# A change to a kernel

A Trainium2 kernel in raw Bass for eight cores. Each change is traced through the code before it is run; then its result is given, and at the end why.

## The inputs

From the reference program:

~~~python
kernel_name = 'mk_conv_seq_d1_conv_nchw256_fca91c'
_drawn_inputs = setup_inputs
def setup_inputs(seed: int = 0):
    np.random.seed(seed)
    _w = jnp.asarray
    def _rec_inputs():
        import jax
        import jax.numpy as jnp
        _gk = jax.random.key(seed)
        x = -0.0002091 + 1 * jax.random.normal(jax.random.fold_in(_gk, 1), (32, 256, 56, 56), jnp.float32)
        return x
    x = _rec_inputs()
    def _L0_conv_setup():
        import jax, jax.numpy as jnp
        import numpy as np
        N, C, H, W = (32, 256, 56, 56)
        COUT = 256
        E = 4
        D = 64
        EPS = 1e-05
        def _batchnorm(x, scale, bias):
            m = jnp.mean(x, axis=(0, 2, 3), keepdims=True)
            v = jnp.var(x, axis=(0, 2, 3), keepdims=True)
            xn = (x - m) * jax.lax.rsqrt(v + EPS)
            return xn * scale[None, :, None, None] + bias[None, :, None, None]
        key = jax.random.key(seed)
        ks = jax.random.split(key, 8)
        x = jax.random.normal(ks[0], (N, C, H, W), dtype=jnp.float32)
        dw_w = jax.random.normal(ks[1], (C, 1, 3, 3), dtype=jnp.float32) * 0.1
        bn1_scale = jnp.ones((C,), jnp.float32)
        bn1_bias = jnp.zeros((C,), jnp.float32)
        proj_w = jax.random.normal(ks[2], (D, C), dtype=jnp.float32) * 0.05
        proj_b = jnp.zeros((D,), jnp.float32)
        prototypes = jax.random.normal(ks[3], (E, D), dtype=jnp.float32) * 0.02
        gamma = jnp.array(1.0, jnp.float32)
        expert_w = jax.random.normal(ks[4], (E, COUT, C), dtype=jnp.float32) * 0.05
        bn2_scale = jnp.ones((COUT,), jnp.float32)
        bn2_bias = jnp.zeros((COUT,), jnp.float32)
        return {'x': x, 'dw_w': dw_w, 'bn1_scale': bn1_scale, 'bn1_bias': bn1_bias, 'proj_w': proj_w, 'proj_b': proj_b, 'prototypes': prototypes, 'gamma': gamma, 'expert_w': expert_w, 'bn2_scale': bn2_scale, 'bn2_bias': bn2_bias}
    _L0_conv_all = _L0_conv_setup()
    _L0_conv_in = {k: v for k, v in _L0_conv_all.items() if k in ('dw_w', 'bn1_scale', 'bn1_bias', 'proj_w', 'proj_b', 'prototypes', 'gamma', 'expert_w', 'bn2_scale', 'bn2_bias', )}
    del _L0_conv_all
    return {
        "x": x,
        "L0_conv_dw_w": _L0_conv_in["dw_w"],
        "L0_conv_bn1_scale": _L0_conv_in["bn1_scale"],
        "L0_conv_bn1_bias": _L0_conv_in["bn1_bias"],
        "L0_conv_proj_w": _L0_conv_in["proj_w"],
        "L0_conv_proj_b": _L0_conv_in["proj_b"],
        "L0_conv_prototypes": _L0_conv_in["prototypes"],
        "L0_conv_gamma": _L0_conv_in["gamma"],
        "L0_conv_expert_w": _L0_conv_in["expert_w"],
        "L0_conv_bn2_scale": _L0_conv_in["bn2_scale"],
        "L0_conv_bn2_bias": _L0_conv_in["bn2_bias"],
    }
def setup_inputs(seed=0):
    import zlib
    import numpy as np
    out = dict(_drawn_inputs(seed))
    spreads = {'L0_conv_bn1_scale': (1.0, 0.2),
     'L0_conv_bn1_bias': (0.0, 0.1),
     'L0_conv_proj_b': (0.0, 0.676),
     'L0_conv_bn2_scale': (1.0, 0.2),
     'L0_conv_bn2_bias': (0.0, 0.1)}
    factors = {}
    for name, (base, spread) in spreads.items():
        noise = np.random.default_rng([zlib.crc32(name.encode()), seed]).standard_normal(out[name].shape)
        drawn = base * np.exp(spread * noise) if base else spread * noise
        out[name] = jnp.asarray(drawn.astype(out[name].dtype))
    for name, factor in factors.items():
        out[name] = (out[name] * factor).astype(out[name].dtype)
    return out
~~~

## The kernel

This version passes the check below. Parts that the changes do not touch are left out, as marked.

~~~python
from contextlib import ExitStack
import numpy as np
import concourse.bass as bass
from concourse import mybir
fp32 = mybir.dt.float32
bf16 = mybir.dt.bfloat16
ALU = mybir.AluOpType
ACT = mybir.ActivationFunctionType
AX = mybir.AxisListType
N, C, H, W = 32, 256, 56, 56
E, D, COUT = 4, 64, 256
EPS = 1e-5
CORES = 8
OWN = COUT // CORES
P = 128
G = C // P
PIX = N * H * W
TAPS = 9
SIDE = 8
POS = SIDE * SIDE
HALO = 2
GRID = H // SIDE
GRID_ROW = GRID * N
COLS = GRID * GRID_ROW
DOWN = COLS - GRID_ROW
SUB = COLS // 4
PAIRS = C // 2
X_SLOTS, STAGE_SLOTS = 4, 4
BANK = 512
TOP = [(r, c) for c in reversed(range(SIDE)) for r in range(HALO)]
LEFT = [(r, c) for c in range(HALO) for r in range(HALO, SIDE)]
INNER = [(r, c) for r in range(HALO, SIDE) for c in range(HALO, SIDE)]
QUAD = P // 4
BASE = TOP + LEFT + INNER
SOURCE = BASE[:QUAD]
BELOW_AT, BASE_AT, BESIDE_AT = 0, QUAD, 3 * QUAD
CORNER_FROM, CORNER_AT, CORNER_STEP = len(TOP) - 4, QUAD // 2, 4
UNUSED = (-1, -1)
WINDOW = [(r + SIDE, c) for r, c in TOP] + [UNUSED] * (QUAD - CORNER_AT) + BASE + [(r, c + SIDE) for r, c in SOURCE]
for _i, (_r, _c) in enumerate(TOP[CORNER_FROM:]):
    WINDOW[CORNER_AT + _i * CORNER_STEP] = (_r + SIDE, _c + SIDE)
LAST_ROW = slice(BELOW_AT, BELOW_AT + len(TOP), 2)
LAST_COL = slice(SOURCE.index((0, 0)), SOURCE.index((SIDE - 1, 0)) + 1)
CORNER_LAST_ROW = slice(WINDOW.index((SIDE, SIDE + 1)), QUAD, 2 * CORNER_STEP)
CORNER_LAST_COL = slice(WINDOW.index((SIDE, SIDE)), QUAD, CORNER_STEP)
LAST_COL_ROWS = [r for r, c in SOURCE[LAST_COL]] + [r for r, c in WINDOW[CORNER_LAST_COL]]
_USED = [w for w in WINDOW if w != UNUSED and max(w) < SIDE + HALO]
assert len(WINDOW) == P and BELOW_AT + len(TOP) == CORNER_AT and len(BASE) == POS
assert set(_USED) == {(r, c) for r in range(SIDE + HALO) for c in range(SIDE + HALO)} and len(_USED) == len(set(_USED))
assert WINDOW[LAST_ROW] == [(SIDE, c) for c in reversed(range(SIDE))] and all(c == 0 for r, c in SOURCE[LAST_COL])
assert WINDOW[CORNER_LAST_ROW] == [(SIDE, SIDE + 1), (SIDE, SIDE)] and all(c == SIDE for r, c in WINDOW[CORNER_LAST_COL])
TERMS = 3
ROW_GROUPS = 4
GROUP_ROWS = TERMS * TAPS
PLACE = POS // ROW_GROUPS * P
BLOCK_PAIRS = 8
BLOCK_CH = 2 * BLOCK_PAIRS
BLOCKS = PAIRS // BLOCK_PAIRS
AT_ONCE = 16
PARTS = POS // AT_ONCE
OF_GROUP = AT_ONCE // ROW_GROUPS
PART_COLS = OF_GROUP * BLOCK_CH
AHEAD = 2
PART_PAIRS = [i for i in range(BLOCK_PAIRS) if i % 3][:PARTS]
PREPARE_AT = 4
KEPT = 192
KEPT_FIRST = 88
SENT = COLS - KEPT
ALL_TILES = PIX // P
SENT_TILES = POS * SENT // P
TILES = 8
TILES_OF = [2, 6] + [TILES] * (SENT_TILES // TILES - 1)
SENT_UNITS = len(TILES_OF)
TILES_OF += [TILES] * ((ALL_TILES - SENT_TILES) // TILES)
TILE_FROM = [sum(TILES_OF[:u]) for u in range(len(TILES_OF) + 1)]
UNITS = len(TILES_OF)
CV_SLOTS = 3
EXPERT_COLS = E * OWN
COLUMNS = EXPERT_COLS + D + E
TILE_AT = BANK // 2
FLUSHES = 16
FLUSH_PAIRS = PAIRS // FLUSHES
BLOCK_ENDS = [33, 65, 86, 95, UNITS]
MEASURED_PER_UNIT = 4
PIECES = 16
PIECE_TILES = ALL_TILES // PIECES
PIECE = PIECE_TILES * OWN
R_SLOTS, RING_SLOTS, LATE_SLOTS = 5, 4, 5
OWN_AT = [2 * FLUSHES + 8 * (i + 1) for i in range(R_SLOTS)]
X_PLACES = R_SLOTS + RING_SLOTS + LATE_SLOTS
PE_PIECES = (2, 4, 6, 9, 11, 14)
OTHER_PIECES = [i for i in range(PIECES) if i not in PE_PIECES]
SCALE_ORDER = [0, 2, 1, 4, 3, 6, 5, 9, 7, 8, 11, 10, 14, 12, 13, 15]
BANK_TILES = [13, 12, 12, 12]
TERM_AT = 32
TAPS_SIZE = 2 * BLOCK_CH * POS
X_SIZE = X_SLOTS * 2 * COLS
EDGE_SIZE = X_SLOTS * 2 * GRID_ROW
KEPT_SIZE = KEPT_FIRST * KEPT
PROD_SIZE = TILES * (EXPERT_COLS + D)
MIXED = ALL_TILES * OWN
LATE_AT = PROD_SIZE + MIXED
KEPT_AT = TAPS_SIZE + X_SIZE + EDGE_SIZE + PLACE // 2
ARENA = max(KEPT_AT + KEPT_SIZE, LATE_AT + LATE_SLOTS * PIECE)
RING = STAGE_SLOTS * COLS
RESID_KEPT = (PAIRS - KEPT_FIRST) * KEPT
assert CV_SLOTS * G * TILES * P <= RING and RING_SLOTS * PIECE <= RING and RESID_KEPT + STAGE_SLOTS * 24 <= R_SLOTS * PIECE
assert sum(BANK_TILES) == PIECE_TILES and max(BANK_TILES) * OWN <= BANK and PAIRS % FLUSHES == KEPT_FIRST % FLUSH_PAIRS == 0
assert TILE_FROM[-1] == ALL_TILES and SENT_TILES * P == POS * SENT
def build(nc, x, x_last_row, x_last_col, taps, term_masks, taps_place, bn1s, bn1b, proj, projT, projb, protoT, gamma,
          experts, bn2s, bn2b, x_own, out):
    conv = nc.dram_tensor("conv_scratch", (PAIRS, G * POS, SENT), fp32, kind="Internal").ap()
    conv_kept_dram = nc.dram_tensor("conv_of_last_columns", (PAIRS, G * POS, KEPT), fp32, kind="Internal").ap()
# ... lines 114 to 117 left out
    with ctx:
        def sb(name, shape, dt=fp32):
            return ctx.enter_context(nc.sbuf_tensor(name, shape, dt))
        def sem(name):
            return ctx.enter_context(nc.semaphore(name))
        arena = sb("taps_x_kept_then_mixture", [P, ARENA])
        taps_at = arena[:, 0:TAPS_SIZE].rearrange("p (b c o) -> p b c o", b=2, o=POS)
        x_all = arena[:, TAPS_SIZE:TAPS_SIZE + X_SIZE]
        x_ring = x_all.rearrange("p (s h q) -> p s h q", s=X_SLOTS, h=2)
        x_rows = x_all.rearrange("p (s y q) -> p s y q", s=X_SLOTS, q=GRID_ROW)
        EDGE_AT = TAPS_SIZE + X_SIZE
        edge = arena[0:QUAD, EDGE_AT:EDGE_AT + EDGE_SIZE].rearrange("p (s y n) -> p s y n", s=X_SLOTS, n=N)
        place = arena[:, EDGE_AT + EDGE_SIZE:KEPT_AT].bitcast(bf16).rearrange("p (i k) -> p i k", k=P)
        kept_first = arena[:, KEPT_AT:KEPT_AT + KEPT_SIZE].rearrange("p (c q) -> p c q", q=KEPT)
        mixed = arena[:, PROD_SIZE:LATE_AT]
        mixture = mixed.rearrange("p (t o) -> p t o", o=OWN)
        SQ_AT = TILES * EXPERT_COLS
        prod = arena[:, 0:SQ_AT].rearrange("p (t e o) -> p t e o", t=TILES, e=E)
        squares = arena[:, SQ_AT:PROD_SIZE].rearrange("p (t d) -> p t d", d=D)
# ... lines 137 to 142 left out
        def kept_columns(first, count=1):
            where, at = (kept_first, first) if first < KEPT_FIRST else (kept_second, first - KEPT_FIRST)
            return where[:, at:at + count]
        def x_res(i):
            slot = i % X_PLACES
            where, at = (resid, slot) if slot < R_SLOTS else (ring, slot - R_SLOTS)
            if slot >= R_SLOTS + RING_SLOTS:
                where, at = arena[:, LATE_AT:ARENA], slot - R_SLOTS - RING_SLOTS
            return where[:, at * PIECE:(at + 1) * PIECE].rearrange("p (t o) -> p t o", o=OWN)
# ... lines 152 to 171 left out
        constant = sb("constant_of_distance", [P, E])
# ... lines 173 to 197 left out
        psum = [ctx.enter_context(nc.psum_tensor(f"psum{i}", [P, 4 * BANK], fp32)) for i in range(2)]
        def unit_psum(u):
            return psum[u % 2][:, 0:TILES_OF[u] * TILE_AT].rearrange("p (t c) -> p t c", c=TILE_AT)
        def part_with(p):
            block, i = p // BLOCK_PAIRS + 1, p % BLOCK_PAIRS
            return (block, PART_PAIRS.index(i)) if block < BLOCKS and i in PART_PAIRS else None
        def parts_by(p):
            return sum(part_with(q) is not None for q in range(p + 1))
        def part_places(block, part):
            return taps_at[:, block % 2, :, AT_ONCE * part:AT_ONCE * (part + 1)].rearrange("p c (g i) -> p c g i", g=ROW_GROUPS)
        def part_psum(half, at):
            return (psum[half].rearrange("p (g q) -> p g q", q=BANK)[:, :, at:at + PART_COLS]
                    .rearrange("p g (i c) -> p c g i", i=OF_GROUP))
        place_in, taps_in, params_in = sem("place_loaded"), sem("taps_loaded"), sem("params_loaded")
        terms_ready = sem("tap_terms_ready")
        fold_ready, folded, fold_copied = sem("fold_ready"), sem("folded"), sem("fold_copied")
        placed, placed_act, placed_dve = sem("placed"), sem("placed_kept_by_act"), sem("placed_kept_by_dve")
        x_in = [sem(f"x_loaded{i}") for i in range(X_SLOTS)]
        cleared, cleared_pool, below_copied = sem("outside_cleared"), sem("outside_cleared_by_pool"), sem("below_copied")
        below_copied_pool = sem("below_copied_by_pool")
        beside_copied, edge_copied = sem("beside_copied"), sem("edge_copied")
        conv_done, conv_kept, conv_measured = sem("conv_done"), sem("conv_kept"), sem("conv_measured")
        conv_out = [sem(f"conv_stored{i}") for i in range(STAGE_SLOTS)]
        aggregated, averages, centred = sem("aggregated"), sem("averages"), sem("centred")
        var_ready, root_ready, norm_ready = sem("var_ready"), sem("root_ready"), sem("norm_ready")
        step_done = sem("vector_step_done")
        cv_in = [sem(f"conv_loaded{i}") for i in range(CV_SLOTS)]
        y_ready, unit_done, squared = sem("y_ready"), sem("unit_done"), sem("squared")
        summed_q, beyond_ready, exp_ready, gated = sem("q_summed"), sem("beyond_ready"), sem("exp_ready"), sem("gated")
        kept_copied, kept_out = sem("kept_copied"), sem("kept_stored")
        x_res_in = [sem(f"x_own_loaded{i}") for i in range(X_PLACES)]
        shifted, scaled, summed, out_ready = sem("x_shifted"), sem("mixture_scaled"), sem("summed"), sem("out_ready")
        ident_cleared, ident_ready, pe_summed, shift_ready = sem("identity_cleared"), sem("identity_ready"), sem("summed_by_pe"), sem("shift_terms_ready")
        out_stored = sem("out_stored")
        N_PARAMS = 10
        X_LOADS = 16 * 7
        def load_halo(queue, p):
            s, across = p % X_SLOTS, len(TOP) // 2
            for h in range(2):
                queue.dma_start(x_rows[CORNER_AT:QUAD:CORNER_STEP, s, h * GRID:(h + 1) * GRID - 1, 0:GRID_ROW - N],
                             x[p, CORNER_FROM:len(TOP), h].rearrange("o (y q) -> o y q", q=GRID_ROW)[:, 1:, N:]
                             ).then_inc(x_in[s], 16)
            queue.dma_start(x_ring[CORNER_LAST_ROW, s, :, DOWN:COLS - N], x_last_row[p, across - 2:across, :, N:]).then_inc(x_in[s], 16)
            queue.dma_start(x_rows[CORNER_LAST_COL, s, :, GRID_ROW - N:], x_last_col[p, SIDE:]).then_inc(x_in[s], 16)
            queue.dma_start(x_ring[LAST_ROW, s, :, DOWN:], x_last_row[p]).then_inc(x_in[s], 16)
            queue.dma_start(edge[LAST_COL, s], x_last_col[p, 0:SIDE]).then_inc(x_in[s], 16)
        block = ctx.enter_context(nc.Block())
        @block.sync
        def _(sp):
            def load_patch(p):
                sp.dma_start(x_ring[BASE_AT:BESIDE_AT, p % X_SLOTS], x[p]).then_inc(x_in[p % X_SLOTS], 16)
            sp.dma_start(tap_rows, taps).then_inc(taps_in, 16)
            sp.dma_start(masks[:, :], term_masks).then_inc(taps_in, 16)
            load_patch(0)
            sp.dma_start(place, taps_place).then_inc(place_in, 16)
            for p in range(1, X_SLOTS):
                load_patch(p)
            for p in range(X_SLOTS):
                if p < X_SLOTS // 2:
                    sp.wait_ge(cleared, p + 1)
                else:
                    sp.wait_ge(cleared_pool, p + 1 - X_SLOTS // 2)
                load_halo(sp, p)
            with nc.allow_non_contiguous_dma(reason="small parameters, once"):
                sp.dma_start(proj_rows[:, :], proj).then_inc(params_in, 16)
                sp.dma_start(proto_d[:, :], protoT).then_inc(params_in, 16)
                sp.dma_start(proj_bias[:, :], projb.rearrange("(p a) -> p a", a=1)).then_inc(params_in, 16)
                sp.dma_start(gam[:, 0:1], gamma.partition_broadcast(P)).then_inc(params_in, 16)
                sp.dma_start(weights[:, :, 0:EXPERT_COLS], experts.rearrange("(g p) n -> p g n", g=G)).then_inc(params_in, 16)
# ... lines 267 to 270 left out
                for i, v in enumerate((bn2s, bn2b)):
                    sp.dma_start(bn2[:, i, :], v.partition_broadcast(P)).then_inc(params_in, 16)
            for p in range(PAIRS):
                if p + X_SLOTS < PAIRS:
                    sp.wait_ge(conv_done, p + 1)
                    load_patch(p + X_SLOTS)
                sp.wait_ge(conv_kept, p + 1)
                sp.dma_start(conv[p], stage[:, p % STAGE_SLOTS, 0:SENT]).then_inc(conv_out[p % STAGE_SLOTS], 16)
            for stored in conv_out:
                sp.wait_ge(stored, 16 * (PAIRS // STAGE_SLOTS))
            sp.wait_ge(conv_measured, PAIRS)
            sp.wait_ge(kept_copied, PAIRS)
            def load_conv(u):
                pixels, first = (conv_pixels, 0) if u < SENT_UNITS else (kept_pixels, SENT_TILES)
                sp.dma_start(y[:, u % CV_SLOTS, :, 0:TILES_OF[u] * P],
                             pixels[:, :, (TILE_FROM[u] - first) * P:(TILE_FROM[u + 1] - first) * P]
                             ).then_inc(cv_in[u % CV_SLOTS], 16)
            def load_own(i):
                sp.dma_start(x_res(i), x_own[:, i * PIECE:(i + 1) * PIECE].rearrange("p (t o) -> p t o", o=OWN)
                             ).then_inc(x_res_in[i % X_PLACES], 16)
# ... lines 291 to 317 left out
        def _(pe):
            pe.wait_ge(place_in, 16)
            pe.wait_ge(terms_ready, 1)
            def place_part(block, part, half, at):
                for i in range(AT_ONCE):
                    i, group = divmod(i, ROW_GROUPS)
                    rows, to = slice(32 * group, 32 * group + GROUP_ROWS), group * BANK + at + i * BLOCK_CH
                    done = nc.tensor.matmul(psum[half][:, to:to + BLOCK_CH], place[rows, OF_GROUP * part + i, :],
                                            tap_terms[rows, block * BLOCK_CH:(block + 1) * BLOCK_CH], start=True, stop=True)
                return done
            for part in range(PARTS):
                half, i = divmod(part, PARTS // 2)
                done = place_part(0, part, half, i * PART_COLS)
                if i == PARTS // 2 - 1:
                    done.then_inc(placed, 1)
            pe.wait_ge(placed_act, PARTS // 2)
            pe.wait_ge(placed_dve, PARTS // 2)
            for p in range(PAIRS):
                s, block = p % X_SLOTS, p // BLOCK_PAIRS
                if p >= 2:
                    pe.wait_ge(conv_kept, p - 1)
                    if part_with(p - 2):
                        pe.wait_ge(placed_act, PARTS // 2 + parts_by(p - 2))
                if p % BLOCK_PAIRS == 0:
                    pe.wait_ge(placed_act, PARTS // 2 + parts_by(p - 1))
                pe.wait_ge(below_copied, p + 1)
                pe.wait_ge(below_copied_pool, p + 1)
                pe.wait_ge(beside_copied, p + 1)
                pe.wait_ge(edge_copied, p + 1)
                for j in range(COLS // SUB):
                    for h in range(2):
                        done = nc.tensor.matmul(psum[p % 2][h * POS:(h + 1) * POS, j * BANK:j * BANK + SUB],
                                                taps_at[:, block % 2, 2 * (p % BLOCK_PAIRS) + h, :],
                                                x_ring[:, s, h, j * SUB:(j + 1) * SUB], start=True, stop=True)
                if part_with(p):
                    done = place_part(*part_with(p), p % 2, SUB)
                done.then_inc(conv_done, 1)
            pe.wait_ge(conv_kept, PAIRS)
            pe.wait_ge(fold_ready, 1)
            fold = psum[1][:, 3 * BANK:4 * BANK]
            for g in range(G):
                nc.tensor.matmul(fold[:, g * E:(g + 1) * E], proj_rows[:, g * P:(g + 1) * P], linear[:, :],
                                 start=True, stop=True)
            nc.tensor.matmul(fold[:, G * E:(G + 1) * E], ones[:, :], from_bias_sq[:, :],
                             start=True, stop=True).then_inc(folded, 1)
            pe.wait_ge(aggregated, PAIRS)
            nc.tensor.matmul(psum[0][:, 0:PAIRS], half_mean[:, :], mv1[:, :, 0], start=True, stop=True).then_inc(averages, 1)
            nc.tensor.matmul(psum[1][:, 0:G], mv1[:, :, 0], half_col[:, :], start=True, stop=True)
            pe.wait_ge(centred, 1)
            nc.tensor.matmul(psum[1][:, BANK:BANK + G], spread[:, :], half_col[:, :], start=True, stop=True).then_inc(averages, 1)
            pe.wait_ge(fold_copied, 1)
            for u in range(UNITS):
                pe.wait_ge(y_ready, G * (u + 1))
                if u >= 2:
                    pe.wait_ge(gated, u - 1)
                for t in range(TILES_OF[u]):
                    for g in range(G):
                        done = nc.tensor.matmul(unit_psum(u)[:, t, 0:COLUMNS], y[:, u % CV_SLOTS, g, t * P:(t + 1) * P],
                                                weights[:, g, :], start=g == 0, stop=g == G - 1)
                done.then_inc(unit_done, 1)
            pe.wait_ge(aggregated, PAIRS + 1)
            nc.tensor.matmul(psum[0][:, 0:OWN], all_mean[:, :], mv2[:, :, 0], start=True, stop=True).then_inc(averages, 1)
            pe.wait_ge(centred, 2)
            nc.tensor.matmul(psum[1][:, 0:OWN], all_mean[:, :], spread2[:, :], start=True, stop=True).then_inc(averages, 1)
            pe.wait_ge(ident_ready, 1)
            for k, i in enumerate(PE_PIECES):
                pe.wait_ge(x_res_in[i % X_PLACES], 16 * (i // X_PLACES + 1))
                pe.wait_ge(scaled, SCALE_ORDER.index(i) + 1)
                pe.wait_ge(shift_ready, 1)
                if k >= 2:
                    pe.wait_ge(out_ready, PE_PIECES[k - 2] + 1)
                first = 0
                for bank, n in enumerate(BANK_TILES):
# ... lines 391 to 397 left out
                    first += n
                done.then_inc(pe_summed, 1)
        @block.gpsimd
        def _(pool):
            for i in range(X_SLOTS // 2, X_SLOTS):
                nc.gpsimd.memset(x_ring[0:QUAD, i], 0.0)
                nc.gpsimd.memset(edge[:, i], 0.0).then_inc(cleared_pool, 1)
            nc.gpsimd.memset(ident[:, :], 0.0).then_inc(ident_cleared, 1)
            pool.wait_ge(ident_cleared, 1)
            nc.gpsimd.affine_select(out=ident[:, :], in_=ident[:, :], compare_op=ALU.not_equal, fill=1.0, base=0,
                                    pattern=[[-1, P]], channel_multiplier=1).then_inc(ident_ready, 1)
            def copy_edge(p):
                if p >= AHEAD + 1:
                    pool.wait_ge(kept_copied, p - AHEAD)
                pool.wait_ge(x_in[p % X_SLOTS], X_LOADS * (p // X_SLOTS + 1))
                nc.gpsimd.tensor_copy(x_rows[BESIDE_AT:P, p % X_SLOTS, :, GRID_ROW - N:],
                                      edge[:, p % X_SLOTS]).then_inc(edge_copied, 1)
                nc.gpsimd.tensor_copy(x_ring[BELOW_AT:BELOW_AT + len(TOP), p % X_SLOTS, 1, 0:DOWN],
                                      x_ring[BASE_AT:BASE_AT + len(TOP), p % X_SLOTS, 1, GRID_ROW:]).then_inc(below_copied_pool, 1)
            pool.wait_ge(ident_ready, 1)
            for p in range(AHEAD):
                copy_edge(p)
                pool.wait_ge(edge_copied, p + 1)
                pool.wait_ge(below_copied_pool, p + 1)
            for p in range(PAIRS):
                if p + AHEAD < PAIRS:
                    copy_edge(p + AHEAD)
                    pool.wait_ge(edge_copied, p + AHEAD + 1)
                    pool.wait_ge(below_copied_pool, p + AHEAD + 1)
                pool.wait_ge(conv_kept, p + 1)
                nc.gpsimd.tensor_copy(kept_columns(p)[:, 0], stage[:, p % STAGE_SLOTS, SENT:COLS]).then_inc(kept_copied, 1)
            pool.wait_ge(norm_ready, 2)
            for i in OTHER_PIECES:
                pool.wait_ge(x_res_in[i % X_PLACES], 16 * (i // X_PLACES + 1))
                own = x_res(i)
                nc.gpsimd.tensor_tensor(own, own, aff2[:, 1, :].unsqueeze(1).broadcast_to([P, PIECE_TILES, OWN]),
                                        ALU.add).then_inc(shifted, 1)
        @block.scalar
        def _(act):
            def copy_below(p):
                act.wait_ge(x_in[p % X_SLOTS], X_LOADS * (p // X_SLOTS + 1))
                nc.scalar.activation(x_ring[BELOW_AT:BELOW_AT + len(TOP), p % X_SLOTS, 0, 0:DOWN],
                                     x_ring[BASE_AT:BASE_AT + len(TOP), p % X_SLOTS, 0, GRID_ROW:], ACT.Copy
                                     ).then_inc(below_copied, 1)
            for p in range(AHEAD):
                copy_below(p)
                if p == 0:
                    act.wait_ge(placed, 1)
                    for part in range(PARTS // 2):
                        nc.scalar.activation(part_places(0, part), part_psum(0, part * PART_COLS), ACT.Copy).then_inc(placed_act, 1)
            for p in range(PAIRS):
                if p + AHEAD < PAIRS:
                    copy_below(p + AHEAD)
                act.wait_ge(conv_done, p + 1)
                if part_with(p):
                    nc.scalar.activation(part_places(*part_with(p)), part_psum(p % 2, SUB), ACT.Copy).then_inc(placed_act, 1)
                if p >= STAGE_SLOTS:
                    act.wait_ge(conv_out[p % STAGE_SLOTS], 16 * (p // STAGE_SLOTS))
                    act.wait_ge(kept_copied, p - STAGE_SLOTS + 1)
                    act.wait_ge(conv_measured, p - STAGE_SLOTS + 1)
                nc.scalar.activation(stage[:, p % STAGE_SLOTS].rearrange("p (j q) -> p j q", q=SUB),
                                     psum[p % 2][:, :].rearrange("p (j q) -> p j q", q=BANK)[:, :, 0:SUB],
                                     ACT.Copy).then_inc(conv_kept, 1)
                if p + X_SLOTS < PAIRS:
                    load_halo(act, p + X_SLOTS)
            nc.scalar.activation(root_of_one[:, :], ones[:, 0:1], ACT.Sqrt)
            act.wait_ge(var_ready, 1)
            nc.scalar.activation(root1[:, :], var1[:, :], ACT.Sqrt).then_inc(root_ready, 1)
            def make_y(u):
                s = u % CV_SLOTS
                act.wait_ge(cv_in[s], 16 * (u // CV_SLOTS + 1))
                for g in range(G):
                    here = y[:, s, g, 0:TILES_OF[u] * P]
                    nc.scalar.activation(here, here, ACT.Relu, bias=aff1[:, 1, g:g + 1],
                                         scale=aff1[:, 0, g:g + 1]).then_inc(y_ready, 1)
            act.wait_ge(norm_ready, 1)
            make_y(0)
            for u in range(UNITS):
                if u + 1 < UNITS:
                    make_y(u + 1)
                act.wait_ge(unit_done, u + 1)
                if u >= 1:
                    act.wait_ge(summed_q, u)
                nc.scalar.activation(squares[:, 0:TILES_OF[u]], unit_psum(u)[:, :, EXPERT_COLS:EXPERT_COLS + D], ACT.Square).then_inc(squared, 1)
                act.wait_ge(beyond_ready, u + 1)
                n = TILES_OF[u]
                nc.scalar.activation(exps[:, 0:n], beyond[:, 0:n], ACT.Exp, scale=gam[:, 2:3]).then_inc(exp_ready, 1)
            nc.scalar.activation(root_of_one[:, :], ones[:, 0:1], ACT.Sqrt)
            act.wait_ge(var_ready, 2)
            nc.scalar.activation(root2[:, :], var2[:, :], ACT.Sqrt).then_inc(root_ready, 1)
            for i in range(PIECES):
                if i not in PE_PIECES:
                    act.wait_ge(summed, OTHER_PIECES.index(i) + 1)
                    piece = mixed[:, i * PIECE:(i + 1) * PIECE]
                    nc.scalar.activation(piece, piece, ACT.Relu).then_inc(out_ready, 1)
                    continue
                k = PE_PIECES.index(i)
                act.wait_ge(pe_summed, k + 1)
                split = i * PIECE + BANK_TILES[0] * OWN
                rest = BANK_TILES[1] * OWN
# ... lines 498 to 502 left out
        def _(dve):
            steps = [0]
            def step(instruction):
                instruction.then_inc(step_done, 1)
                steps[0] += 1
                dve.wait_ge(step_done, steps[0])
            for i in range(X_SLOTS // 2):
                nc.vector.memset(x_ring[0:QUAD, i], 0.0)
                nc.vector.memset(edge[:, i], 0.0).then_inc(cleared, 1)
            nc.vector.memset(ones[:, :], 1.0)
            dve.wait_ge(taps_in, 32)
            step(nc.vector.tensor_copy(tap_high[:, 0], tap_rows))
            step(nc.vector.tensor_tensor(tap_rest[:, 0], tap_rows, tap_high[:, 0], ALU.subtract))
            step(nc.vector.tensor_copy(tap_high[:, 1], tap_rest[:, 0]))
            nc.vector.tensor_tensor(tap_rest[:, 1], tap_rest[:, 0], tap_high[:, 1], ALU.subtract)
            step(nc.vector.tensor_scalar(tap_chosen[:, 0], tap_high[:, 0], masks[:, 0:1], None, ALU.mult))
            step(nc.vector.scalar_tensor_tensor(tap_chosen[:, 1], tap_high[:, 1], masks[:, 1:2], tap_chosen[:, 0], ALU.mult, ALU.add))
            nc.vector.scalar_tensor_tensor(tap_terms[:, :], tap_rest[:, 1], masks[:, 2:3], tap_chosen[:, 1], ALU.mult, ALU.add
                                           ).then_inc(terms_ready, 1)
            def copy_beside(p):
                s = p % X_SLOTS
                dve.wait_ge(x_in[s], X_LOADS * (p // X_SLOTS + 1))
                nc.vector.tensor_copy(x_rows[BESIDE_AT:P, s, :, 0:GRID_ROW - N],
                                      x_rows[BASE_AT:BASE_AT + QUAD, s, :, N:]).then_inc(beside_copied, 1)
            dve.wait_ge(placed, 2)
            for part in range(PARTS // 2):
                nc.vector.tensor_copy(part_places(0, PARTS // 2 + part), part_psum(1, part * PART_COLS)).then_inc(placed_dve, 1)
            for p in range(AHEAD):
                copy_beside(p)
            def prepare():
                dve.wait_ge(params_in, 16 * N_PARAMS)
                step(nc.vector.tensor_scalar(from_bias[:, :], proto_d[:, :], proj_bias[:, 0:1], None, ALU.subtract))
                nc.vector.tensor_scalar(linear[:, :], from_bias[:, :], -2.0, None, ALU.mult)
# ... lines 536 to 548 left out
            for p in range(PAIRS):
                if p + AHEAD < PAIRS:
                    copy_beside(p + AHEAD)
                dve.wait_ge(conv_kept, p + 1)
                for j in range(COLS // SUB):
                    done = nc.vector.bn_stats(st1[:, p % STAGE_SLOTS, 6 * j:6 * (j + 1)],
                                              stage[:, p % STAGE_SLOTS, j * SUB:(j + 1) * SUB])
                done.then_inc(conv_measured, 1)
                dve.wait_ge(conv_measured, p + 1)
                nc.vector.bn_aggr(mv1[:, p, :], st1[:, p % STAGE_SLOTS, :]).then_inc(aggregated, 1)
                if p == PREPARE_AT:
                    prepare()
            def about_mean(n, off, off_sq, spread_of, mv, mean_everywhere):
                step(nc.vector.tensor_tensor(off, mv[:, :, 0], mean_everywhere, ALU.subtract))
                step(nc.vector.tensor_tensor(off_sq, off, off, ALU.mult))
                nc.vector.tensor_tensor(spread_of, off_sq, mv[:, :, 1], ALU.add).then_inc(centred, 1)
            def normalise(n, var, mean, var_eps, root, inverse, newton, aff, params):
                nc.vector.tensor_scalar(var_eps, var, EPS, None, ALU.add).then_inc(var_ready, 1)
                dve.wait_ge(root_ready, n)
                step(nc.vector.reciprocal(inverse, root))
                step(nc.vector.tensor_tensor(newton, inverse, inverse, ALU.mult))
                step(nc.vector.tensor_tensor(newton, newton, var_eps, ALU.mult))
                step(nc.vector.tensor_scalar(newton, newton, -0.5, 1.5, ALU.mult, ALU.add))
                step(nc.vector.tensor_tensor(inverse, inverse, newton, ALU.mult))
                step(nc.vector.tensor_tensor(aff[:, 0, :], inverse, params[:, 0, :], ALU.mult))
                step(nc.vector.tensor_tensor(newton, mean, aff[:, 0, :], ALU.mult))
                nc.vector.tensor_tensor(aff[:, 1, :], params[:, 1, :], newton, ALU.subtract).then_inc(norm_ready, 1)
            dve.wait_ge(folded, 1)
            fold = psum[1][:, 3 * BANK:4 * BANK]
            nc.vector.tensor_copy(weights[:, :, EXPERT_COLS + D:], fold[:, 0:G * E].rearrange("p (g e) -> p g e", g=G))
            nc.vector.tensor_copy(constant[:, :], fold[:, G * E:(G + 1) * E]).then_inc(fold_copied, 1)
            dve.wait_ge(aggregated, PAIRS)
            dve.wait_ge(averages, 1)
            about_mean(1, off_mean[:, :], off_mean_sq[:, :], spread[:, :], mv1, psum[0][:, 0:PAIRS])
            dve.wait_ge(averages, 2)
            step(nc.vector.tensor_copy(mean1[:, :], psum[1][:, 0:G]))
            normalise(1, psum[1][:, BANK:BANK + G], mean1[:, :], var1[:, :], root1[:, :], inv1[:, :], tmp1[:, :], aff1, bn1)
            blocks = list(zip([0] + BLOCK_ENDS[:-1], BLOCK_ENDS))
            to_measure = []
            def measure(count):
                done = None
                for b, k in to_measure[:count]:
                    first, end = blocks[b]
                    done = nc.vector.bn_stats(st2[:, k, b].rearrange("p h s -> p (h s)"),
                                              mixture[:, TILE_FROM[first]:TILE_FROM[end], 2 * k:2 * k + 2])
                del to_measure[:count]
                return done
            for u in range(UNITS):
                here, n = unit_psum(u), TILES_OF[u]
                def by_tile(a):
                    return a[:, 0:n].unsqueeze(2).broadcast_to([P, n, E])
                dve.wait_ge(squared, u + 1)
                nc.vector.tensor_tensor(dist[:, 0:n], here[:, :, EXPERT_COLS + D:COLUMNS],
                                        constant[:, :].unsqueeze(1).broadcast_to([P, n, E]), ALU.add)
                nc.vector.tensor_reduce(out=q_norm[:, 0:n], in_=squares[:, 0:n], axis=AX.X, op=ALU.add).then_inc(summed_q, 1)
                dve.wait_ge(summed_q, u + 1)
                step(nc.vector.tensor_tensor(dist[:, 0:n], dist[:, 0:n], by_tile(q_norm), ALU.add))
                step(nc.vector.tensor_reduce(out=nearest[:, 0:n], in_=dist[:, 0:n], axis=AX.X, op=ALU.min))
                nc.vector.tensor_tensor(beyond[:, 0:n], dist[:, 0:n], by_tile(nearest), ALU.subtract).then_inc(beyond_ready, 1)
                dve.wait_ge(exp_ready, u + 1)
                step(nc.vector.tensor_reduce(out=total[:, 0:n], in_=exps[:, 0:n], axis=AX.X, op=ALU.add))
                step(nc.vector.reciprocal(inv_total[:, 0:n], total[:, 0:n]))
# ... lines 611 to 615 left out
                measure(MEASURED_PER_UNIT)
                dve.wait_ge(gated, u + 1)
                step(nc.vector.tensor_reduce(out=mixture[:, TILE_FROM[u]:TILE_FROM[u + 1], :],
                                             in_=prod[:, 0:n].rearrange("p t e o -> p t o e"), axis=AX.X, op=ALU.add))
# ... lines 620 to 623 left out
            done.then_inc(aggregated, 1)
            dve.wait_ge(aggregated, PAIRS + 1)
            dve.wait_ge(averages, 3)
            step(nc.vector.tensor_copy(mean2[:, :], psum[0][:, 0:OWN]))
            about_mean(2, off2[:, :], off2_sq[:, :], spread2[:, :], mv2, mean2[:, :])
            dve.wait_ge(averages, 4)
            normalise(2, psum[1][:, 0:OWN], mean2[:, :], var2[:, :], root2[:, :], inv2[:, :], tmp2[:, :], aff2, bn2)
            def scale(i):
                piece = mixture[:, i * PIECE_TILES:(i + 1) * PIECE_TILES, :]
                nc.vector.tensor_tensor(piece, piece, aff2[:, 0, :].unsqueeze(1).broadcast_to([P, PIECE_TILES, OWN]),
                                        ALU.mult).then_inc(scaled, 1)
            dve.wait_ge(norm_ready, 2)
            to_scale = list(SCALE_ORDER)
            scale(to_scale.pop(0))
# ... lines 638 to 647 left out
            for k, i in enumerate(OTHER_PIECES):
                ahead = OTHER_PIECES[min(k + 1, len(OTHER_PIECES) - 1)]
                while ahead in to_scale:
                    scale(to_scale.pop(0))
                dve.wait_ge(scaled, SCALE_ORDER.index(i) + 1)
                dve.wait_ge(shifted, k + 1)
                piece = mixture[:, i * PIECE_TILES:(i + 1) * PIECE_TILES, :]
                nc.vector.tensor_tensor(piece, piece, x_res(i), ALU.add).then_inc(summed, 1)
def places():
    at = np.zeros((P, POS // ROW_GROUPS, P), np.float32)
    for o in range(POS):
        part, group, i = o // AT_ONCE, o % AT_ONCE // OF_GROUP, o % OF_GROUP
        for t in range(TAPS):
            k = WINDOW.index((o // SIDE + t // 3, o % SIDE + t % 3))
            for term in range(TERMS):
                at[32 * group + term * TAPS + t, OF_GROUP * part + i, k] = 1.0
    return at.astype(mybir.dt.np(bf16))
def term_masks():
    at = np.zeros((ROW_GROUPS, 32, TERMS), np.float32)
    for term in range(TERMS):
        at[:, term * TAPS:(term + 1) * TAPS, term] = 1.0
    return at.reshape(P, TERMS)
def kernel(**inputs):
# ... lines 671 to 695 left out
    def own(core):
        mine = slice(core * OWN, (core + 1) * OWN)
        laid = {
            "experts": arr["expert_w"][:, mine].transpose(2, 0, 1).reshape(C, EXPERT_COLS),
            "bn2s": arr["bn2_scale"][mine], "bn2b": arr["bn2_bias"][mine],
            "x_own": by_patch[mine].transpose(2, 1, 0).reshape(P, MIXED),
        }
        return {k: np.ascontiguousarray(v) for k, v in laid.items()}
    laid = [{**shared, **own(core)} for core in range(CORES)]
    nc = bacc.Bacc("TRN2", target_bir_lowering=False, num_devices=CORES)
    args = {k: nc.dram_tensor(f"in_{k}", v.shape, mybir.dt.from_np(v.dtype), kind="ExternalInput").ap()
            for k, v in laid[0].items()}
    out = nc.dram_tensor("out", (P, MIXED), fp32, kind="ExternalOutput").ap()
# ... lines 709 to 719 left out
~~~

## The check

Each version is built for the chip and then run in the instruction-level simulator with its race detector on. The run must end, and the outputs must be finite and agree with the reference within bounds. A version can fail by a data race, a semaphore race, a deadlock, NaN or inf, wrong values, a read of memory that it has not written, or a refusal by the build. The simulator fills memory that was never written with NaN and refuses most reads of bytes that still belong to an earlier tile.

## Change 1, to the kernel above

~~~diff
--- before.py
+++ after.py
@@ -41,6 +41,7 @@
     WINDOW[CORNER_AT + _i * CORNER_STEP] = (_r + SIDE, _c + SIDE)
 LAST_ROW = slice(BELOW_AT, BELOW_AT + len(TOP), 2)
 LAST_COL = slice(SOURCE.index((0, 0)), SOURCE.index((SIDE - 1, 0)) + 1)
+BESIDE_LAST_COL = slice(BESIDE_AT + LAST_COL.start, BESIDE_AT + LAST_COL.stop)
 CORNER_LAST_ROW = slice(WINDOW.index((SIDE, SIDE + 1)), QUAD, 2 * CORNER_STEP)
 CORNER_LAST_COL = slice(WINDOW.index((SIDE, SIDE)), QUAD, CORNER_STEP)
 LAST_COL_ROWS = [r for r, c in SOURCE[LAST_COL]] + [r for r, c in WINDOW[CORNER_LAST_COL]]
@@ -95,12 +96,11 @@
 TERM_AT = 32
 TAPS_SIZE = 2 * BLOCK_CH * POS
 X_SIZE = X_SLOTS * 2 * COLS
-EDGE_SIZE = X_SLOTS * 2 * GRID_ROW
 KEPT_SIZE = KEPT_FIRST * KEPT
 PROD_SIZE = TILES * (EXPERT_COLS + D)
 MIXED = ALL_TILES * OWN
 LATE_AT = PROD_SIZE + MIXED
-KEPT_AT = TAPS_SIZE + X_SIZE + EDGE_SIZE + PLACE // 2
+KEPT_AT = TAPS_SIZE + X_SIZE + PLACE // 2
 ARENA = max(KEPT_AT + KEPT_SIZE, LATE_AT + LATE_SLOTS * PIECE)
 RING = STAGE_SLOTS * COLS
 RESID_KEPT = (PAIRS - KEPT_FIRST) * KEPT
@@ -125,9 +125,7 @@
         x_all = arena[:, TAPS_SIZE:TAPS_SIZE + X_SIZE]
         x_ring = x_all.rearrange("p (s h q) -> p s h q", s=X_SLOTS, h=2)
         x_rows = x_all.rearrange("p (s y q) -> p s y q", s=X_SLOTS, q=GRID_ROW)
-        EDGE_AT = TAPS_SIZE + X_SIZE
-        edge = arena[0:QUAD, EDGE_AT:EDGE_AT + EDGE_SIZE].rearrange("p (s y n) -> p s y n", s=X_SLOTS, n=N)
-        place = arena[:, EDGE_AT + EDGE_SIZE:KEPT_AT].bitcast(bf16).rearrange("p (i k) -> p i k", k=P)
+        place = arena[:, TAPS_SIZE + X_SIZE:KEPT_AT].bitcast(bf16).rearrange("p (i k) -> p i k", k=P)
         kept_first = arena[:, KEPT_AT:KEPT_AT + KEPT_SIZE].rearrange("p (c q) -> p c q", q=KEPT)
         mixed = arena[:, PROD_SIZE:LATE_AT]
         mixture = mixed.rearrange("p (t o) -> p t o", o=OWN)
@@ -212,10 +210,11 @@
         terms_ready = sem("tap_terms_ready")
         fold_ready, folded, fold_copied = sem("fold_ready"), sem("folded"), sem("fold_copied")
         placed, placed_act, placed_dve = sem("placed"), sem("placed_kept_by_act"), sem("placed_kept_by_dve")
-        x_in = [sem(f"x_loaded{i}") for i in range(X_SLOTS)]
+        patch_in = [sem(f"patch_loaded{i}") for i in range(X_SLOTS)]
+        halo_in = [sem(f"halo_loaded{i}") for i in range(X_SLOTS)]
         cleared, cleared_pool, below_copied = sem("outside_cleared"), sem("outside_cleared_by_pool"), sem("below_copied")
         below_copied_pool = sem("below_copied_by_pool")
-        beside_copied, edge_copied = sem("beside_copied"), sem("edge_copied")
+        beside_copied = sem("beside_copied")
         conv_done, conv_kept, conv_measured = sem("conv_done"), sem("conv_kept"), sem("conv_measured")
         conv_out = [sem(f"conv_stored{i}") for i in range(STAGE_SLOTS)]
         aggregated, averages, centred = sem("aggregated"), sem("averages"), sem("centred")
@@ -230,22 +229,26 @@
         ident_cleared, ident_ready, pe_summed, shift_ready = sem("identity_cleared"), sem("identity_ready"), sem("summed_by_pe"), sem("shift_terms_ready")
         out_stored = sem("out_stored")
         N_PARAMS = 10
-        X_LOADS = 16 * 7
-        def load_halo(queue, p):
-            s, across = p % X_SLOTS, len(TOP) // 2
+        HALO_LOADS = 16 * 6
+        def load_corner(queue, p):
+            s = p % X_SLOTS
             for h in range(2):
                 queue.dma_start(x_rows[CORNER_AT:QUAD:CORNER_STEP, s, h * GRID:(h + 1) * GRID - 1, 0:GRID_ROW - N],
                              x[p, CORNER_FROM:len(TOP), h].rearrange("o (y q) -> o y q", q=GRID_ROW)[:, 1:, N:]
-                             ).then_inc(x_in[s], 16)
-            queue.dma_start(x_ring[CORNER_LAST_ROW, s, :, DOWN:COLS - N], x_last_row[p, across - 2:across, :, N:]).then_inc(x_in[s], 16)
-            queue.dma_start(x_rows[CORNER_LAST_COL, s, :, GRID_ROW - N:], x_last_col[p, SIDE:]).then_inc(x_in[s], 16)
-            queue.dma_start(x_ring[LAST_ROW, s, :, DOWN:], x_last_row[p]).then_inc(x_in[s], 16)
-            queue.dma_start(edge[LAST_COL, s], x_last_col[p, 0:SIDE]).then_inc(x_in[s], 16)
+                             ).then_inc(halo_in[s], 16)
+        def load_corner_ends(queue, p):
+            s, across = p % X_SLOTS, len(TOP) // 2
+            queue.dma_start(x_ring[CORNER_LAST_ROW, s, :, DOWN:COLS - N], x_last_row[p, across - 2:across, :, N:]).then_inc(halo_in[s], 16)
+            queue.dma_start(x_rows[CORNER_LAST_COL, s, :, GRID_ROW - N:], x_last_col[p, SIDE:]).then_inc(halo_in[s], 16)
+        def load_last(queue, p):
+            s = p % X_SLOTS
+            queue.dma_start(x_ring[LAST_ROW, s, :, DOWN:], x_last_row[p]).then_inc(halo_in[s], 16)
+            queue.dma_start(x_rows[BESIDE_LAST_COL, s, :, GRID_ROW - N:], x_last_col[p, 0:SIDE]).then_inc(halo_in[s], 16)
         block = ctx.enter_context(nc.Block())
         @block.sync
         def _(sp):
             def load_patch(p):
-                sp.dma_start(x_ring[BASE_AT:BESIDE_AT, p % X_SLOTS], x[p]).then_inc(x_in[p % X_SLOTS], 16)
+                sp.dma_start(x_ring[BASE_AT:BESIDE_AT, p % X_SLOTS], x[p]).then_inc(patch_in[p % X_SLOTS], 16)
             sp.dma_start(tap_rows, taps).then_inc(taps_in, 16)
             sp.dma_start(masks[:, :], term_masks).then_inc(taps_in, 16)
             load_patch(0)
@@ -257,7 +260,9 @@
                     sp.wait_ge(cleared, p + 1)
                 else:
                     sp.wait_ge(cleared_pool, p + 1 - X_SLOTS // 2)
-                load_halo(sp, p)
+                load_corner(sp, p)
+                load_corner_ends(sp, p)
+                load_last(sp, p)
             with nc.allow_non_contiguous_dma(reason="small parameters, once"):
                 sp.dma_start(proj_rows[:, :], proj).then_inc(params_in, 16)
                 sp.dma_start(proto_d[:, :], protoT).then_inc(params_in, 16)
@@ -274,6 +279,7 @@
                 if p + X_SLOTS < PAIRS:
                     sp.wait_ge(conv_done, p + 1)
                     load_patch(p + X_SLOTS)
+                    load_last(sp, p + X_SLOTS)
                 sp.wait_ge(conv_kept, p + 1)
                 sp.dma_start(conv[p], stage[:, p % STAGE_SLOTS, 0:SENT]).then_inc(conv_out[p % STAGE_SLOTS], 16)
             for stored in conv_out:
@@ -343,7 +349,7 @@
                 pe.wait_ge(below_copied, p + 1)
                 pe.wait_ge(below_copied_pool, p + 1)
                 pe.wait_ge(beside_copied, p + 1)
-                pe.wait_ge(edge_copied, p + 1)
+                pe.wait_ge(halo_in[s], HALO_LOADS * (p // X_SLOTS + 1))
                 for j in range(COLS // SUB):
                     for h in range(2):
                         done = nc.tensor.matmul(psum[p % 2][h * POS:(h + 1) * POS, j * BANK:j * BANK + SUB],
@@ -401,28 +407,25 @@
         def _(pool):
             for i in range(X_SLOTS // 2, X_SLOTS):
                 nc.gpsimd.memset(x_ring[0:QUAD, i], 0.0)
-                nc.gpsimd.memset(edge[:, i], 0.0).then_inc(cleared_pool, 1)
+                nc.gpsimd.memset(x_rows[BESIDE_AT:P, i, :, GRID_ROW - N:], 0.0).then_inc(cleared_pool, 1)
+                pool.wait_ge(cleared_pool, i + 1 - X_SLOTS // 2)
             nc.gpsimd.memset(ident[:, :], 0.0).then_inc(ident_cleared, 1)
             pool.wait_ge(ident_cleared, 1)
             nc.gpsimd.affine_select(out=ident[:, :], in_=ident[:, :], compare_op=ALU.not_equal, fill=1.0, base=0,
                                     pattern=[[-1, P]], channel_multiplier=1).then_inc(ident_ready, 1)
-            def copy_edge(p):
+            def copy_below(p):
                 if p >= AHEAD + 1:
                     pool.wait_ge(kept_copied, p - AHEAD)
-                pool.wait_ge(x_in[p % X_SLOTS], X_LOADS * (p // X_SLOTS + 1))
-                nc.gpsimd.tensor_copy(x_rows[BESIDE_AT:P, p % X_SLOTS, :, GRID_ROW - N:],
-                                      edge[:, p % X_SLOTS]).then_inc(edge_copied, 1)
+                pool.wait_ge(patch_in[p % X_SLOTS], 16 * (p // X_SLOTS + 1))
                 nc.gpsimd.tensor_copy(x_ring[BELOW_AT:BELOW_AT + len(TOP), p % X_SLOTS, 1, 0:DOWN],
                                       x_ring[BASE_AT:BASE_AT + len(TOP), p % X_SLOTS, 1, GRID_ROW:]).then_inc(below_copied_pool, 1)
             pool.wait_ge(ident_ready, 1)
             for p in range(AHEAD):
-                copy_edge(p)
-                pool.wait_ge(edge_copied, p + 1)
+                copy_below(p)
                 pool.wait_ge(below_copied_pool, p + 1)
             for p in range(PAIRS):
                 if p + AHEAD < PAIRS:
-                    copy_edge(p + AHEAD)
-                    pool.wait_ge(edge_copied, p + AHEAD + 1)
+                    copy_below(p + AHEAD)
                     pool.wait_ge(below_copied_pool, p + AHEAD + 1)
                 pool.wait_ge(conv_kept, p + 1)
                 nc.gpsimd.tensor_copy(kept_columns(p)[:, 0], stage[:, p % STAGE_SLOTS, SENT:COLS]).then_inc(kept_copied, 1)
@@ -435,7 +438,7 @@
         @block.scalar
         def _(act):
             def copy_below(p):
-                act.wait_ge(x_in[p % X_SLOTS], X_LOADS * (p // X_SLOTS + 1))
+                act.wait_ge(patch_in[p % X_SLOTS], 16 * (p // X_SLOTS + 1))
                 nc.scalar.activation(x_ring[BELOW_AT:BELOW_AT + len(TOP), p % X_SLOTS, 0, 0:DOWN],
                                      x_ring[BASE_AT:BASE_AT + len(TOP), p % X_SLOTS, 0, GRID_ROW:], ACT.Copy
                                      ).then_inc(below_copied, 1)
@@ -446,8 +449,6 @@
                     for part in range(PARTS // 2):
                         nc.scalar.activation(part_places(0, part), part_psum(0, part * PART_COLS), ACT.Copy).then_inc(placed_act, 1)
             for p in range(PAIRS):
-                if p + AHEAD < PAIRS:
-                    copy_below(p + AHEAD)
                 act.wait_ge(conv_done, p + 1)
                 if part_with(p):
                     nc.scalar.activation(part_places(*part_with(p)), part_psum(p % 2, SUB), ACT.Copy).then_inc(placed_act, 1)
@@ -459,7 +460,11 @@
                                      psum[p % 2][:, :].rearrange("p (j q) -> p j q", q=BANK)[:, :, 0:SUB],
                                      ACT.Copy).then_inc(conv_kept, 1)
                 if p + X_SLOTS < PAIRS:
-                    load_halo(act, p + X_SLOTS)
+                    load_corner(act, p + X_SLOTS)
+                if p + AHEAD < PAIRS:
+                    copy_below(p + AHEAD)
+                if p + X_SLOTS < PAIRS:
+                    load_corner_ends(act, p + X_SLOTS)
             nc.scalar.activation(root_of_one[:, :], ones[:, 0:1], ACT.Sqrt)
             act.wait_ge(var_ready, 1)
             nc.scalar.activation(root1[:, :], var1[:, :], ACT.Sqrt).then_inc(root_ready, 1)
@@ -508,7 +513,7 @@
                 dve.wait_ge(step_done, steps[0])
             for i in range(X_SLOTS // 2):
                 nc.vector.memset(x_ring[0:QUAD, i], 0.0)
-                nc.vector.memset(edge[:, i], 0.0).then_inc(cleared, 1)
+                nc.vector.memset(x_rows[BESIDE_AT:P, i, :, GRID_ROW - N:], 0.0).then_inc(cleared, 1)
             nc.vector.memset(ones[:, :], 1.0)
             dve.wait_ge(taps_in, 32)
             step(nc.vector.tensor_copy(tap_high[:, 0], tap_rows))
@@ -521,7 +526,7 @@
                                            ).then_inc(terms_ready, 1)
             def copy_beside(p):
                 s = p % X_SLOTS
-                dve.wait_ge(x_in[s], X_LOADS * (p // X_SLOTS + 1))
+                dve.wait_ge(patch_in[s], 16 * (p // X_SLOTS + 1))
                 nc.vector.tensor_copy(x_rows[BESIDE_AT:P, s, :, 0:GRID_ROW - N],
                                       x_rows[BASE_AT:BASE_AT + QUAD, s, :, N:]).then_inc(beside_copied, 1)
             dve.wait_ge(placed, 2)
~~~

### Trace

1. The hunks in diff order.
 - `BESIDE_LAST_COL` is new. `EDGE_SIZE` goes and `KEPT_AT` moves down. `edge` goes, and `place` starts at `TAPS_SIZE + X_SIZE`.
 - `x_in` becomes `patch_in` (1 load per round) and `halo_in` (6 loads). `edge_copied` goes.
 - `load_halo` splits into `load_corner` (2 DMAs), `load_corner_ends` (2) and `load_last` (2). The last column now lands in `x_rows` on the beside partitions.
 - SP issues all three for p 0..3, later `load_patch` and `load_last`.
 - PE waits on `halo_in` instead of `edge_copied`.
 - Pool clears the last column of slots 2, 3 and waits for it. `copy_edge` becomes `copy_below`, behind `patch_in`.
 - ACT's `copy_below` waits on `patch_in` and moves after the stage copy, between the corner loads.
 - DVE clears the last column of slots 0, 1. `copy_beside` waits on `patch_in`.

2. `BESIDE_LAST_COL`. TOP has 16 entries; (0,0) is index 14, (1,0) is 15, and LEFT's c=0 rows r=2..7 are 16..21. LAST_COL is 14:22, so the new slice is 110:118, 8 partitions. `x_last_col[p, 0:SIDE]` has 8 rows, which went to an 8-partition `edge` slice with 14 by 32 elements; `x_rows[..., s, :, 192:224]` is also 14 by 32. The shapes match.

3. Do the other beside partitions (96..109, 118..127) keep zeros in columns 192:224? The memsets cover 96..127 in every slot, `copy_beside` writes only `0:GRID_ROW - N`, and the DMA writes only 110..117. No later access soils them, so the zeros survive all rounds.

4. Semaphore totals. Per round, `halo_in[s]` gets 2 + 2 + 2 DMAs, 96 = `HALO_LOADS`; `patch_in[s]` gets 16. For p=4, SP posts 32 and ACT 64 on `halo_in[0]`, and PE waits for 192. Round 3 loads of slot 0 (p=8) are issued only after `conv_done` 5, which follows that PE wait at p=4. No wait can be met by a later round's increments. Last: p=127, round 32, 3072 and 512. The counts agree.

5. Steady-state overwrites. `load_patch(p+4)` and `load_last(p+4)` wait for `conv_done >= p+1`. Matmul p was issued after both below copies and the beside copy of p, so all readers of that slot are done. `load_last` writes `DOWN:` and columns 192:224, disjoint from the copies' destinations. ACT's corner loads follow its own `conv_done` wait. All ordered.

6. Does moving ACT's copy create a cycle? PE at p=2 needs `below_copied` 3, issued in ACT trip 0 after `conv_kept` 1, which needs only `conv_done` 1. At p=127, the copy is issued in trip 125 and needs patch 127, loaded by SP after `conv_done` 124. SP's `conv_kept` waits also move forward. No cycle is found.

7. Pool's two memsets of one slot now run on partitions 0..31 and then 96..127, different cores. Can `cleared_pool` fire before the first has landed? The Trainium skill states in its GPSIMD reference that an instruction completes only when all eight cores are done, idle ones included, and that each core starts the next instruction after its share of the previous one. The second's completion therefore follows cores 0 and 1 passing the first. The operands start at 96 with 32 partitions, and they are SBUF operands.

8. Arena. `KEPT_AT` falls from 17408 to 2048 + 12544 + 1024 = 15616 words; kept ends at 32512. ARENA = max(32512, 26624 + 7840) = 34464, as before. The mixture now reaches kept at tile 440 instead of 496. Lines ordering `kept_first`'s store against mixture writes are left out; this stays unresolved.

9. Who orders the initial clear of slots 0 and 1 against the below copies? DVE does `nc.vector.memset(x_ring[0:QUAD, i], 0.0)` for i=0, 1, covering partitions 0..31, all 2 × 1568 columns. ACT's `copy_below(0)` writes `x_ring[0:16, 0, 0, 0:1344]`, and Pool's writes `x_ring[0:16, 0, 1, 0:1344]`. These are the same bytes on different engines.

10. Before the change both waited `x_in[0] >= 112`. Six of those seven loads were issued by SP after `sp.wait_ge(cleared, 1)`, so the wait carried the memset's completion. Now both wait `patch_in[0] >= 16`. `load_patch(0)` is issued after only `tap_rows` and `masks` loads, with no wait on `cleared`. That link is gone.

11. Is there another link? ACT's first instruction is `copy_below(0)`; its wait on `placed`, which descends from DVE's `terms_ready`, comes after it. Thus ACT p=0 is open, while ACT p=1 is closed by `placed`. Pool waits before p=0 and 1 only on `cleared_pool`, `ident_cleared`, `ident_ready`, `patch_in` and its own copies, none of which DVE touches. Pool p=0 and p=1 are both open against DVE's memsets of slots 0 and 1.

12. Slots 2 and 3: Pool clears them itself and waits on `cleared_pool`. ACT's p=2 copy follows `conv_done` 1, which needs `below_copied_pool` 1, after those memsets. Those close. DVE's `copy_beside` lies on partitions 96..127 and columns below 192, outside both memsets.

13. Weighing. In practice the memsets probably finish before patch 0 lands, so values could come out right, but no wait enforces it. The write-write pairs in step 11 are unordered on every schedule: DVE's memset against ACT's copy of p=0 and Pool's copies of p=0, 1. They occur at the start of the run, before any other doubt such as step 8. A race detector is forecast to report a data race there.

Verdict before the run: it fails with a data race (chance of passing: 6 in 100).

### Result

The version failed with a data race.

~~~text
RaceCondition: Single-core race (core 0)
WRITE(taps_x_kept_then_mixture) without proper synchronization with prior op WRITE(taps_x_kept_then_mixture) which is DVE instruction #1, but this WRITE is only synchronized with DVE instructions through #0.
Prior Instruction I-8843 : DVE Memset out=[dt.float32@taps_x_kept_then_mixture_set+2048:[[34464, 32], [1, 3136]]] mode=Const constant=0 
Current Instruction I-6563 : ACT Activation wait:S[patch_loaded0]>=16 out=[dt.float32@taps_x_kept_then_mixture_set+2048:[[34464, 16], [1, 1344]]] in=[dt.float32@taps_x_kept_then_mixture_set+1105120:[[34464, 16], [1, 1344]], 0, 1, 0] func=ActivationFunctionType.Copy  update:S[below_copied]++1
~~~

## Trying a fix

Steps 9 to 11 found it: I-8843 is DVE's memset of slot 0, I-6563 ACT's `copy_below(0)`, behind `patch_loaded0` alone. Pool's copies for p = 0 and 1 share the slip. A repair must make both engines wait for `cleared` before their first copies.

~~~diff
--- before.py
+++ after.py
@@ -422,4 +422,5 @@
             pool.wait_ge(ident_ready, 1)
             for p in range(AHEAD):
+                pool.wait_ge(cleared, p + 1)
                 copy_below(p)
                 pool.wait_ge(below_copied_pool, p + 1)
@@ -444,4 +445,5 @@
                                      ).then_inc(below_copied, 1)
             for p in range(AHEAD):
+                act.wait_ge(cleared, p + 1)
                 copy_below(p)
                 if p == 0:
~~~

`cleared` rises once per slot, on the DVE memset behind the slot's 0..31 clear, and DVE waits for nothing first, so no cycle arises. Its second increment follows the first on DVE, so `>= 1` is safe. Slots 2 and 3 were already closed through `cleared_pool` and `conv_done`. The remaining risk is the lower `KEPT_AT`, whose ordering against the mixture lies in left-out lines; likely the flush waits cover it. Chance of passing: 87 in 100.

The patched version passed the check.

The run confirms that waiting for `cleared` clears the report and that no other fault follows in the simulator; the patched version was not run on a chip. It cures the fault. ACT's wait at p = 1 is redundant, since `placed` already orders that copy. The "must" before the patch is too strict: any semaphore chain from the clears to those copies would do. The forecast on flush waits guessed at left-out lines. No run tested either hunk alone.

## Why change 1 failed

The rule, from the Trainium skill's architecture overview, is that engines run in parallel and only a semaphore chain orders their accesses. Before the change, the full count on `x_in` included loads issued behind `cleared`, and so carried the clear.

Without the new wait, a late memset on a chip would put zeros over copied rows, so harm is possible. How often is not run.

The trace in hindsight. Steps 9 to 11 decided it.

Step 7 is false in "different cores": Q7 cores are counted from the operand's start partition, so both 32-partition memsets, at 0 and at 96, run on cores 0 and 1. Its conclusion about `cleared_pool` still holds.

Step 8 rested on left-out lines; its sums recount (15616, 32512, 34464, tiles 440 and 496). The patched version keeps that layout, and the simulator finds no fault in it.

The Pool pairs of step 11 are closed in the patched version by `pool.wait_ge(cleared, p + 1)`. That the memsets "probably finish" first (step 13) is a guess, not run.

To carry over. When a combined load semaphore is split so that a consumer waits on fewer loads, list what the dropped loads' issuer had waited for, such as an initial clear, and check that each consumer that reads or writes the bytes concerned is still ordered after that work, by a direct wait or by another chain.
